# A change to a kernel

A Trainium2 kernel in raw Bass. Each change is traced through the code before it is run; then its result is given, and at the end why.

## The inputs

From the reference program:

~~~python
kernel_name = 'mk_flamingo_gated_d1_seqx_r2_70ffd4'
~~~

The reference program's inputs, by name, type and shape:

~~~text
x: float32 [2, 2048, 512]
ctx_1024: float32 [2, 128, 512]
g_xattn: float32 [1]
g_ffn: float32 [1]
L0_xattn_Wq: float32 [512, 512]
L0_xattn_Wk: float32 [512, 512]
L0_xattn_Wv: float32 [512, 512]
L0_xattn_Wo: float32 [512, 512]
L0_xattn_bq: float32 [512]
L0_xattn_bk: float32 [512]
L0_xattn_bv: float32 [512]
L0_xattn_bo: float32 [512]
L0_ffn_k0: bool [1024, 2048]
L0_ffn_k1: bool [2048, 2048]
L0_ffn_k2: bool [2048, 512]
L0_ffn_s0: float32 []
L0_ffn_s1: float32 []
L0_ffn_s2: float32 []
~~~

## The kernel

This version passes the check below. Parts that the changes do not touch are left out, as marked.

~~~python
from contextlib import ExitStack
import concourse.bass as bass
from concourse import mybir
P = 128
def gated_block_kernel(nc: bass.Bass, x, ctx, g_xattn, g_ffn, Wq, Wk, Wv, Wo, bq, bk, bv, bo,
                       k0, k1, k2, s0, s1, s2, out):
    f32, f16, f8 = mybir.dt.float32, mybir.dt.float16, mybir.dt.float8e5
    u8, u32 = mybir.dt.uint8, mybir.dt.uint32
    ALU = mybir.AluOpType
    ACT = mybir.ActivationFunctionType
    AX = mybir.AxisListType
    TOKENS, D = x.shape
    KEYS_ALL = ctx.shape[0]
    BATCHES = KEYS_ALL // P
    F = k1.shape[0]
    HEAD = 32
    HEADS = D // HEAD
    KT = D // P
    FT = F // P
    G = HEADS // 4
    CHUNK = 256
    TT = CHUNK // P
    CHUNKS = TOKENS // CHUNK
    PER_BATCH = CHUNKS // BATCHES
    U = G * TT
    VW = 2 * HEAD + 2
# ... lines 27 to 36 left out
    PAIRS = FT // 2
# ... lines 38 to 55 left out
    def weave(slot, kind, n, ahead=1):
# ... lines 57 to 72 left out
    for woven_in, later in ((QUERIES, 0), (QUERIES_0, 3)):
        for g in range(G):
            woven_in.setdefault(1 + 2 * g + later, []).extend([(1, ("Q", g)), (1, ("QS", g))])
        for g, slot in enumerate((3 + later, 5 + later, 13, 17)):
            woven_in.setdefault(slot, []).append((1, ("QL", g)))
    QUERIES_0[0] = [(1, (kind, t)) for kind in ("N1", "T1") for t in range(TT)]
    LOOP_ITEMS = [item for where in (QUERIES, WEAVE) for slot in sorted(where) for _, item in where[slot]]
    def woven(s, f):
        items = (QUERIES if f else QUERIES_0).get(s, []) + WEAVE.get(s, [])
        if f == CHUNKS - 2:
            items = [(ahead, item) for ahead, item in items if ahead == 1 and item[0] != "LOAD"]
# ... lines 84 to 98 stand in the diff
        FIRST += first(("PV", k - 2)) if k > 2 else []
# ... lines 100 to 120 stand in the diff
    es = ExitStack()
    with es:
        def sb(name, shape, dt):
            return es.enter_context(nc.sbuf_tensor(name, shape, dt))
        def sem(name):
            return es.enter_context(nc.semaphore(name))
        def pair_of(name):
            return [sem(name + "0"), sem(name + "1")]
        W0 = sb("W0", [P, KT, F], f8)
# ... lines 130 to 134 left out
        V = sb("V", [P, BATCHES, HEADS, VW], f16)
# ... lines 136 to 145 left out
        xT = sb("xT", [P, 2 * KT, CHUNK], f16)
        hT = sb("hT", [P, 2 * KT, CHUNK], f16)
        Qf = sb("Qf", [P, CHUNK], f32)
        Qhl = sb("Qhl", [P, 2, 2, CHUNK], f16)
        Qst = sb("Qst", [P, 2, 4, CHUNK], f16)
        Pf = sb("Pf", [P, 2, 4 * P], f32)
        Phl = sb("Phl", [P, 2, 2, 4 * P], f16)
        PT = sb("PT", [P, 2, 8, P], f16)
# ... lines 154 to 166 left out
        own_head = sb("own_head", [P, 4], f32)
        nmax = sb("nmax", [P, 2, 4], f32)
        rden = sb("rden", [P, 2, 4], f32)
        H0_f = H0[:, :, :, :, :].rearrange("p a i b n -> p (a i b n)").bitcast(f32)
        Wk_f = H0_f[:, 0:KT * D].rearrange("p (k n) -> p k n", k=KT)
        Wo_f = H0_f[:, KT * D:2 * KT * D].rearrange("p (k n) -> p k n", k=KT)
        k0_b = W1[:, :, 4].rearrange("p k i n -> p k (i n)").bitcast(u8)
        Wv_f, Wq_f = (W1[:, q].rearrange("p a i n -> p (a i n)")[:, 0:4 * KT * D].bitcast(f32)
# ... lines 175 to 183 stand in the diff
        Kb = h1[:, :, :, :, :].rearrange("p a b n q -> p (a b n q)").rearrange("p (a k n) -> p a k n", a=2, k=KT)
        bv_b = Phl[:, 0].rearrange("p a n -> p (a n)").bitcast(f32)
        banks = [es.enter_context(nc.psum_tensor(f"bank{n}", [P, 512], f32)) for n in range(8)]
        q_dram = nc.dram_tensor("q_bounce", (G, 2, HEAD, 4, CHUNK), f16, kind="Internal").ap()
        k_dram = nc.dram_tensor("k_bounce", (2, HEAD, KT, 4, BATCHES * P), f16, kind="Internal").ap()
        scalars_in, bq_in, bk_in, bv_in, bo_in, ctx_in, wk_in, wv_in, wq_in, wo_in = (sem(n) for n in (
            "scalars_in", "bq_in", "bk_in", "bv_in", "bo_in", "ctx_in", "wk_in", "wv_in", "wq_in", "wo_in"))
        k0_in, k2_in = sem("k0_in"), sem("k2_in")
        k1_in = [sem(f"k1_in{q}") for q in range(GROUPS)]
        ident_made, ident_zero, v_ones, half_made, masks_made = (
# ... lines 194 to 200 stand in the diff
        wq_hi, wq_lo, wo_hi, wo_lo = sem("wq_hi"), sem("wq_lo"), sem("wo_hi"), sem("wo_lo")
        w0_step, w0_made, w2_made = sem("w0_step"), sem("w0_made"), sem("w2_made")
        w1_signs, w1_made = sem("w1_signs"), [sem(f"w1_made{q}") for q in range(GROUPS)]
        x_loaded, r_copied, out_stored = sem("x_loaded"), sem("r_copied"), sem("out_stored")
        ln_step, ln_mv, ln_var, ln_rstd, n1_ready = (sem(n) for n in (
            "ln_step", "ln_mv", "ln_var", "ln_rstd", "n1_ready"))
        wo_step, wo_mv, wo_var, wo_rstd, n2_ready = (sem(n) for n in (
            "wo_step", "wo_mv", "wo_var", "wo_rstd", "n2_ready"))
        first_turned, first_hi, first_lo = sem("first_turned"), sem("first_hi"), sem("first_lo")
        xs_hi, xs_lo, crossed = sem("xs_hi"), sem("xs_lo"), pair_of("crossed")
        q_done, q_split, q_lo = sem("q_done"), sem("q_split"), sem("q_lo")
        q_kept, q_stacked = pair_of("q_kept"), pair_of("q_stacked")
        s_done, s_max, p_ready, p_hi, p_lo = (sem(n) for n in ("s_done", "s_max", "p_ready", "p_hi", "p_lo"))
        p_turned, p_crossed = sem("p_turned"), pair_of("p_crossed")
        pv_done, recip_done, pv_scaled, attn_ready = (sem(n) for n in (
            "pv_done", "recip_done", "pv_scaled", "attn_ready"))
        wo_done, xb_ready, x1_ready = sem("wo_done"), sem("xb_ready"), sem("x1_ready")
        l0_done, l0_relu, l0_step, l0_t, l0_hi, l0_lo = (sem(n) for n in (
            "l0_done", "l0_relu", "l0_step", "l0_t", "l0_hi", "l0_lo"))
        l1_done, l1_copy, l1_sum, h1_hi, h1_lo = (sem(n) for n in (
            "l1_done", "l1_copy", "l1_sum", "h1_hi", "h1_lo"))
        l2_done, l2_last, out_ready = sem("l2_done"), sem("l2_last"), sem("out_ready")
# ... lines 223 to 237 stand in the diff
        Y_flat, X_flat, R_flat = (b[:, :, :].rearrange("p t d -> p (t d)") for b in (Y, X, R))
        def by_rows(w):
            return w.rearrange("(k p) n -> p k n", p=P)
        def to_all(v, n):
            return v.rearrange("(a n) -> a n", a=1).to_broadcast([P, n])
        k1_rows = k1.rearrange("(k p) (a q n) -> q a p k n", p=P, a=2, q=GROUPS)
        def load_k1(engine, q):
            for a in range(2):
                engine.dma_start(
# ... lines 247 to 249 left out
        def _(sp):
            def load(to, source, semaphore):
                sp.dma_start(to, source).then_inc(semaphore, 16)
# ... lines 253 to 269 left out
            sp.wait_ge(k_lo, BATCHES * KT)
            for a in range(2):
                sp.dma_start(k_dram[a].rearrange("d m j n -> j d m n"), KHL[:, a, :, :]).then_inc(k_kept, 16)
# ... lines 273 to 276 left out
            def attend(item, a):
# ... lines 278 to 298 left out
                if kind == "QL":
                    sp.wait_ge(q_kept[n % 2], nth_sent(a, NG, n, 32))
                    if n >= 2:
                        sp.wait_ge(s_done, nth(a, NU, TT * (n - 2) + TT - 1))
                    else:
                        sp.wait_ge(s_done, nth(a - 1, NU, TT * (n + 2) + TT - 1))
# ... lines 305 to 308 left out
                if kind == "PS":
                    wait_apart(sp, p_lo, nth(a, NU, n))
                    wait_apart(sp, pv_done, nth(a, NU, n - 2))
# ... lines 312 to 323 left out
            for f in range(CHUNKS - 1):
                for s, slot in enumerate(SLOTS):
                    for ahead, item in woven(s, f):
                        attend(item, f + ahead)
                    if f == 0 and slot == ("L2P", GROUPS - 1, 1):
                        sp.wait_ge(v_done, 2 * BATCHES)
# ... lines 330 to 344 left out
        def _(pool):
# ... lines 346 to 353 left out
            pool.memset(V[:, :, :, :], 1.0).then_inc(v_ones, 1)
            def prepare(item):
                kind, n = item
                if kind == "KP":
                    b, m = divmod(n, KT)
                    pool.wait_ge(k_hi, n + 1)
                    pool.tensor_tensor(KHL[:, 1, m, b * P:(b + 1) * P], Kf[n], KHL[:, 0, m, b * P:(b + 1) * P],
# ... lines 361 to 373 stand in the diff
                kind, n = item
                if item == ("LN", TT - 1):
# ... lines 376 to 379 left out
                if kind == "WO":
# ... lines 381 to 390 left out
                if kind == "CT" and a:
                    if n == 0:
                        pool.wait_ge(r_copied, nth(a - 1, 16, 15))
                        pool.wait_ge(n2_ready, nth(a - 1, NT, NT - 1))
# ... lines 395 to 401 stand in the diff
                                       ALU.add).then_inc(attn_ready, 1)
            pool.wait_ge(half_made, 2)
            for a, item in FIRST:
# ... lines 405 to 411 left out
        def _(act):
            def load(to, source, semaphore):
                act.dma_start(to, source).then_inc(semaphore, 16)
# ... lines 415 to 421 left out
            def prepare(item):
                kind, n = item
                if kind == "KP":
                    b, m = divmod(n, KT)
                    act.wait_ge(k_float, n + 1)
                    nc.scalar.activation(KHL[:, 0, m, b * P:(b + 1) * P], Kf[n], ACT.Copy).then_inc(k_hi, 1)
# ... lines 428 to 441 left out
            def exponents(n, a, bank):
                act.wait_ge(s_max, nth(a, NU, n))
                if a == 0 and n >= 2:
                    act.wait_ge(p_turned, n - 1)
                if a:
                    act.wait_ge(p_lo, nth(a, NU, n - 2))
                for j in range(4):
                    last = nc.scalar.activation(
                        Pf[:, n % 2, j * P:(j + 1) * P], bank[:, j * P:(j + 1) * P], ACT.Exp,
                        bias=nmax[:, n % 2, j:j + 1], scale=1.0)
                last.then_inc(p_ready, 1)
            def query_parts(n, a, bank):
# ... lines 454 to 457 left out
                    act.wait_ge(q_kept[n % 2], nth_sent(a - 1, NG, n + 2, 32))
                if a >= 1 and n >= 2:
# ... lines 460 to 468 stand in the diff
                nc.scalar.activation(Qf[:, :], bank[:, 0:CHUNK], ACT.Identity, bias=bq_c[:, n:n + 1],
                                     scale=1 / (XS * WS)).then_inc(q_split, 1)
            def attend_first(item):
# ... lines 472 to 478 stand in the diff
                        act.wait_ge(const_step, 3)
                    to, scale = (hT, h_scale) if kind == "T2" else (xT, XS if kind == "T1" else 1.0)
                    nc.scalar.activation(to[:, 0:KT, n * P:(n + 1) * P], bank.rearrange("p (k n) -> p k n", k=KT),
                                         ACT.Copy, scale=scale).then_inc(first_hi, 1)
                if kind == "QP":
                    query_parts(n, 0, banks[FIRST_BANK["Q", n]])
                if kind == "EX":
                    exponents(n, 0, banks[FIRST_BANK["S", n]])
# ... lines 487 to 492 left out
            def attend(item, a):
                kind, n = item
                bank = banks[LOOP_BANK[item]] if kind in ON_PE else None
                if kind in CUT:
                    k = CUT[kind] + n
                    if kind == "CT":
                        act.wait_ge(attn_ready, nth(a, NU, (G - 1) * TT + n))
# ... lines 500 to 515 left out
                if kind == "PS":
                    act.wait_ge(p_ready, nth(a, NU, n))
                    if a == 1 and n < 2:
                        act.wait_ge(v_lo, BATCHES)
                    if n >= 2:
                        act.wait_ge(p_crossed[n % 2], nth_sent(a, NU, n - 2))
                    elif a >= 2:
                        act.wait_ge(p_crossed[n % 2], nth_sent(a - 1, NU, n + NU - 2))
# ... lines 524 to 611 left out
        def _(dve):
            V_ = nc.vector
            def follow_scalars():
# ... lines 615 to 617 left out
                V_.tensor_scalar(c[:, 4:6], c[:, 2:4], 2.0, -1.0, ALU.mult, ALU.add).then_inc(const_step, 1)
# ... lines 619 to 623 left out
                V_.tensor_tensor(c[:, 11:13], scal[:, 2:4], c[:, 4:6], ALU.mult).then_inc(const_step, 1)
# ... lines 625 to 641 left out
                    .then_inc(const_step, 1)
                dve.wait_ge(const_step, 8)
            def attend_first(item):
# ... lines 645 to 651 stand in the diff
                        scalar=scale, in1=to[:, 0:KT, n * P:(n + 1) * P], op0=ALU.mult, op1=ALU.subtract)\
                        .then_inc(first_lo, 1)
                if kind == "PT":
                    dve.wait_ge(p_hi, n + 1)
                    V_.scalar_tensor_tensor(
# ... lines 657 to 663 stand in the diff
                    V_.reciprocal(rden[:, n % 2, :], v[:, :, 2 * HEAD]).then_inc(recip_done, 1)
                    dve.wait_ge(recip_done, n + 1)
                    V_.tensor_tensor(
                        pvs[:, n % 2, :, :], v[:, :, 0:2 * HEAD],
                        rden[:, n % 2, :].rearrange("p (j o) -> p j o", o=1).to_broadcast([P, 4, 2 * HEAD]),
                        ALU.mult).then_inc(pv_scaled, 1)
                    dve.wait_ge(pv_scaled, n + 1)
                    V_.tensor_tensor(heads, pvs[:, n % 2, :, 0:HEAD], pvs[:, n % 2, :, HEAD:2 * HEAD], ALU.add)\
                        .then_inc(attn_ready, 1)
            def attend(item, a):
                kind, n = item
                first = a == 0
                of = FIRST_BANK if first else LOOP_BANK
                bank = banks[of[item]] if kind in ON_PE else None
                if kind == "LN":
# ... lines 679 to 681 left out
                    if n == TT - 1:
                        wait_apart(dve, ln_step, nth(a, NT, TT - 1))
                        for t in range(TT):
                            last = V_.bn_aggr(mv[:, t, :], stats[:, t, :])
                        last.then_inc(ln_mv, 1)
                if kind == "N1":
                    if n == 0:
                        dve.wait_ge(ln_rstd, a + 1)
                    V_.tensor_scalar(xn[:, n, :], Y[:, n, :], mv[:, n, 0:1], rstd[:, n:n + 1],
                                     ALU.subtract, ALU.mult).then_inc(n1_ready, 1)
                if kind in CUT and not first:
                    k = CUT[kind] + n
                    dve.wait_ge(xs_hi, nth(a - 1, NX, k))
                    if kind == "CT":
                        V_.tensor_tensor(xs[:, k % 2, 1, :], attn[:, n, :], xs[:, k % 2, 0, :], ALU.subtract)\
                            .then_inc(xs_lo, 1)
                    else:
                        V_.scalar_tensor_tensor(
                            out=xs[:, k % 2, 1, :], in0=xn[:, n % 2, :], scalar=XS if kind == "T1" else h_scale,
# ... lines 701 to 707 stand in the diff
                    V_.tensor_reduce(nmax[:, n % 2, :], bank[:, :].rearrange("p (j k) -> p j k", j=4),
                                     AX.X, ALU.max, negate=True).then_inc(s_max, 1)
                if kind == "PS":
                    dve.wait_ge(p_hi, nth(a, NU, n))
                    V_.scalar_tensor_tensor(out=Phl[:, n % 2, 1, :], in0=Pf[:, n % 2, :], scalar=PS,
                                            in1=Phl[:, n % 2, 0, :], op0=ALU.mult, op1=ALU.subtract)\
                        .then_inc(p_lo, 1)
                if kind == "PV" and not first:
                    v = bank[:, :].rearrange("p (j n) -> p j n", j=4)
                    dve.wait_ge(pv_done, nth(a, NU, n))
                    dve.wait_ge(attn_ready, nth(a, NU, n - 2))
                    V_.reciprocal(rden[:, n % 2, :], v[:, :, 2 * HEAD]).then_inc(recip_done, 1)
                    dve.wait_ge(recip_done, nth(a, NU, n))
                    V_.tensor_tensor(
                        pvs[:, n % 2, :, :], v[:, :, 0:2 * HEAD],
                        rden[:, n % 2, :].rearrange("p (j o) -> p j o", o=1).to_broadcast([P, 4, 2 * HEAD]),
                        ALU.mult).then_inc(pv_scaled, 1)
# ... lines 725 to 734 left out
                if kind == "N2":
                    dve.wait_ge(wo_rstd, nth(a, NT, n))
                    V_.tensor_scalar(xn[:, n, :], X[:, n, :], mv2[:, n, 0:1], rstd2[:, n:n + 1],
                                     ALU.subtract, ALU.mult).then_inc(n2_ready, 1)
# ... lines 739 to 754 left out
            def plain_rest(q, half):
                dve.wait_ge(h1_hi, 4 * q + 2 * half + 2)
                V_.scalar_tensor_tensor(out=h1[:, q % 2, 1, 2 * half:2 * half + 2, :],
                                        in0=banks[half][:, :].rearrange("p (j n) -> p j n", j=2), scalar=0.0,
                                        in1=h1[:, q % 2, 0, 2 * half:2 * half + 2, :], op0=ALU.max,
                                        op1=ALU.subtract).then_inc(h1_lo, 2)
            def feed(slot, f):
                kind, n, s = slot
                if kind == "L0":
                    if f:
                        Fi = Fp[:, n % 3]
                        dve.wait_ge(l0_relu, nth(f, NP, n))
                        V_.tensor_tensor(Fi[:, 4:6, :], Fi[:, 1:3, :], Fi[:, 0:1, :].to_broadcast([P, 2, HALF]),
                                         ALU.subtract).then_inc(l0_step, 1)
# ... lines 769 to 771 left out
                        V_.tensor_tensor(Fi[:, 7, :], Fi[:, 3, :], Fi[:, 6, :], ALU.subtract).then_inc(l0_t, 1)
# ... lines 773 to 805 left out
            def prepare(item):
                kind, n = item
                if kind == "CX":
                    dve.wait_ge(ctx_turned, n + 1)
                    V_.tensor_copy(ctxT[:, :, n * P:(n + 1) * P],
                                   banks[FIRST_BANK[item]][:, :].rearrange("p (k n) -> p k n", k=KT))\
                        .then_inc(ctx_taken, 1)
# ... lines 813 to 818 stand in the diff
                if kind == "VP":
                    if n == 0:
                        dve.wait_ge(bv_in, 16)
                    dve.wait_ge(v_done, 2 * n + 2)
                    V_.tensor_tensor(Vf, banks[FIRST_BANK["V", 2 * n]][:, :], bv_b, ALU.add).then_inc(v_float, 1)
                    dve.wait_ge(v_hi, n + 1)
                    V_.scalar_tensor_tensor(
# ... lines 826 to 840 stand in the diff
                                            in1=Wq_hi[:, n, :], op0=ALU.mult, op1=ALU.subtract)\
                        .then_inc(wq_lo, 1)
                if kind == "BO":
                    dve.wait_ge(bo_in, 16)
                    V_.tensor_scalar(bo_b[:, :], bo_b[:, :], tanh_x, None, ALU.mult).then_inc(bo_ready, 1)
                if kind == "CL":
# ... lines 847 to 867 left out
            def weight_step(q, step):
# ... lines 869 to 875 left out
                if step == 1:
                    dve.wait_ge(w1_signs, q + 1)
                    V_.tensor_tensor(Wg[:, A_S3], L11, L21, ALU.subtract, saturate=False).then_inc(made, 1)
                if step == 2:
                    V_.scalar_tensor_tensor(out=Wg[:, A_S1], in0=L21, scalar=-1.0, in1=L22, op0=ALU.mult,
                                            op1=ALU.subtract, saturate=False).then_inc(made, 1)
                if step == 3:
                    dve.wait_ge(made, 1)
                    V_.tensor_tensor(Wg[:, A_S2], L22, Wg[:, A_S3], ALU.subtract, saturate=False).then_inc(made, 1)
                if step == 4:
                    dve.wait_ge(made, 3)
                    dve.wait_ge(l1_done, nth(0, NL1, 7 * q + 6))
                    V_.tensor_tensor(Wg[:, A_S4], L12, Wg[:, A_S2], ALU.subtract, saturate=False).then_inc(made, 1)
# ... lines 889 to 894 left out
            V_.memset(PT[:, 1], 0.0).then_inc(zeros_made, 1)
            V_.memset(own_head[:, :], 0.0).then_inc(head_zero, 1)
            dve.wait_ge(head_zero, 1)
            for j in range(4):
                V_.memset(own_head[j * HEAD:(j + 1) * HEAD, j:j + 1], 1.0).then_inc(head_made, 1)
# ... lines 900 to 920 left out
        def _(pe):
            mm, turn = nc.tensor.matmul, nc.tensor.transpose
# ... lines 923 to 929 stand in the diff
            def turn_four(bank, of, semaphore):
                for k in range(4):
                    last = turn(bank[:, k * P:(k + 1) * P], of(k), ident[:, :])
                last.then_inc(semaphore, 1)
            def begin(item):
                kind, n = item
                if kind == "WARM":
# ... lines 937 to 943 stand in the diff
                before = user_before(FIRST_ITEMS, FIRST_BANK, item)
                if before is not None and not (kind == "V" and n % 2):
                    pe.wait_ge(*released(before, 0))
                if kind == "CX":
# ... lines 948 to 951 left out
                if kind == "K":
                    if n == 0:
                        pe.wait_ge(ctx_taken, BATCHES)
                        pe.wait_ge(wk_in, 16)
                    b, m = divmod(n, KT)
                    for k in range(KT):
                        last = mm(bank[:, 0:P], Wk_f[:, k, m * P:(m + 1) * P], ctxT[:, k, b * P:(b + 1) * P],
                                  start=k == 0, stop=k == KT - 1)
                    last.then_inc(k_done, 1)
                if kind == "V":
                    if n == 0:
                        pe.wait_ge(wv_in, 16)
                    b, half = divmod(n, 2)
                    columns = slice(half * D // 2, (half + 1) * D // 2)
                    for k in range(KT):
                        last = mm(bank[:, columns], ctxT[:, k, b * P:(b + 1) * P], Wv_f[:, k, columns],
                                  start=k == 0, stop=k == KT - 1, skip_group_check=True)
                    last.then_inc(v_done, 1)
                if kind == "T1":
# ... lines 971 to 977 stand in the diff
                    turn_four(bank, lambda k: xn[:, n, k * P:(k + 1) * P], first_turned)
                if kind == "PT":
                    pe.wait_ge(p_ready, n + 1)
                    turn_four(bank, lambda j: Pf[:, n % 2, j * P:(j + 1) * P], p_turned)
# ... lines 982 to 998 stand in the diff
                    if n == 0:
                        pe.wait_ge(v_lo, 1)
                    pe.wait_ge(p_lo, n + 1)
                    weighted(n, bank, 0)
# ... lines 1003 to 1009 stand in the diff
                    w_h, w_l = (w[:, k, n * P:(n + 1) * P] for w in (Wq_hi, Wq_lo))
                    mm(bank[:, 0:CHUNK], w_h, xT[:, k, :], start=k == 0, stop=False)
# ... lines 1012 to 1019 stand in the diff
                    last = mm(o, PT[:, n % 2, 4 + j, :], v, start=False, stop=True)
                last.then_inc(pv_done, 1)
            def projected(n, bank):
                for k in range(KT):
                    c_h, c_l = (xT[:, KT * hl + k, n * P:(n + 1) * P] for hl in range(2))
                    mm(bank[:, :], c_h, Wo_hi[:, k, :], start=k == 0, stop=False)
                    mm(bank[:, :], c_h, Wo_lo[:, k, :], start=False, stop=False)
                    last = mm(bank[:, :], c_l, Wo_hi[:, k, :], start=False, stop=k == KT - 1)
                last.then_inc(wo_done, 1)
            def attend(item, a):
# ... lines 1030 to 1032 left out
                batch = a // PER_BATCH
# ... lines 1034 to 1038 left out
                bank = banks[LOOP_BANK[item]]
                if kind == "Q":
                    if n == 0:
                        pe.wait_ge(crossed[0], nth_sent(a, NX, 0))
# ... lines 1043 to 1049 stand in the diff
                        pe.wait_ge(q_stacked[g % 2], nth_sent(a, NG, g, 32))
                    for j in range(4):
                        last = mm(bank[:, j * P:(j + 1) * P], Qst[:, g % 2, j, t * P:(t + 1) * P],
                                  Kst[:, 4 * g + j, batch, :], start=True, stop=True)
# ... lines 1054 to 1060 stand in the diff
            def plain_product(q, s):
                half, pairs = PLAIN[s]
                if s == 0:
# ... lines 1064 to 1068 left out
                for i in pairs:
                    if q == 0:
                        pe.wait_ge(l0_lo, i + 1)
                    for j in range(2):
                        o = banks[half][:, j * CHUNK:(j + 1) * CHUNK]
                        for b in range(2):
# ... lines 1075 to 1077 left out
                            last = mm(o, w, H0[:, 1, i, 2 * b:2 * b + 2, :], start=False,
                                      stop=i == PAIRS - 1 and b == 1, skip_group_check=True)
                last.then_inc(l1_done, 1)
            def feed(slot, f):
                kind, n, s = slot
                if kind == "L0":
                    if f == 0 and n % 2 == 0:
                        pe.wait_ge(w0_made, n + 2)
                    if n == 0 and f == 0:
                        pe.wait_ge(first_lo, NX)
# ... lines 1088 to 1098 left out
                    for half in range(2):
                        o = banks[n % 3][:, half * CHUNK:(half + 1) * CHUNK]
                        for k in range(KT):
# ... lines 1102 to 1104 left out
                            last = mm(o, w, hT[:, KT + k, :], start=False, stop=k == KT - 1)
                    last.then_inc(l0_done, 1)
# ... lines 1107 to 1109 left out
                if kind == "L1":
# ... lines 1111 to 1129 left out
                    for i in range(PAIRS):
                        if s == P1 and n == 0:
                            pe.wait_ge(l0_lo, nth(f, NP, i))
                        for j in range(2):
                            o = banks[bank][:, j * HALF:(j + 1) * HALF]
                            w = W1[:, n, a_of, i, j * P:(j + 1) * P]
                            first = opens and i == 0 and j == 0
                            mm(o, w, H0[:, 0, i, b_of, :], start=first, stop=False, skip_group_check=True)
                            last = mm(o, w, H0[:, 1, i, b_of, :], start=False, stop=i == PAIRS - 1,
                                      skip_group_check=True)
                    last.then_inc(l1_done, 1)
            def second_feed(q, h, f, once=False):
                if h == 0:
                    wait_apart(pe, h1_lo, nth(f, NH, 4 * q + 3))
                if q == 0 and h == 0 and once:
                    pe.wait_ge(w2_made, 1)
                    pe.wait_ge(v_float, BATCHES)
                if q == 0 and h == 0 and not once:
                    wait_apart(pe, out_ready, nth(f - 1, NT, NT - 1))
                for t in range(TT):
                    for jj in range(2):
# ... lines 1151 to 1153 left out
                        last = mm(banks[3 + t][:, :], lo, w2, start=False,
                                  stop=q == GROUPS - 1 and h == 1 and jj == 1)
                    if q == GROUPS - 1 and h == 1:
                        last.then_inc(l2_last, 1)
                if not (q == GROUPS - 1 and h == 1):
                    last.then_inc(l2_done, 1)
# ... lines 1160 to 1204 left out
~~~

## The check

Each version is built for the chip and then run in the instruction-level simulator with its race detector on. The run must end, and the outputs must be finite and agree with the reference within bounds. A version can fail by a data race, a semaphore race, a deadlock, NaN or inf, wrong values, a read of memory that it has not written, or a refusal by the build. The simulator fills memory that was never written with NaN and refuses most reads of bytes that still belong to an earlier tile. The race detector takes semaphore waits and drains, with what follows from them, as order. Queue order serves between TensorE's matmuls and transposes, except in the row-tile case below; on another engine it does not order a compute instruction's write after an earlier compute instruction's read, whatever the distance. It also counts as data races, when nothing orders them, two engines on one PSUM bank and 32-partition quadrant, reads included; two matmuls from different row tiles of one tiling mode into one bank and quadrant; and two Pool instructions in which different Q7 cores both read or both write the same 16 partitions, the cores being counted from each operand's start partition. A wait on an engine's compute instruction covers its earlier compute instructions. Most reads of SBUF or PSUM bytes last written under another tensor's name are refused, padding included.

## Change 1, to the kernel above

~~~diff
--- before.py
+++ after.py
@@ -84,15 +84,17 @@
         return items
     def first(*items):
         return [(0, (kind, n)) for kind, n in items]
-    FIRST = first(("LN", 0), ("LN", 1), ("N1", 0), ("N1", 1), ("WARM", 14), ("T1", 0), ("T1", 1), ("CQ", 0), ("CQ", 1), ("CQ", 2),
-                  ("CQ", 3), ("CX", 0), ("CX", 1), ("WARM", 6), ("SCALARS", 0), ("Q", 0), ("Q", 1), ("QP", 0), ("QD", 0),
-                  ("K", 0), ("KP", 0), ("QP", 1), ("KM", 0), ("K", 1), ("KP", 1), ("KM", 1), ("QD", 1), ("S", 0))
-    EARLY = {1: first(("KP", 2), ("KM", 2)), 2: first(("QP", 2), ("VP", 0)), 3: first(("KP", 3), ("KM", 3)),
-             4: first(("QP", 3)), 5: first(("KP", 4)), 6: first(("KP", 5)), 7: first(("KP", 6)), 8: first(("KP", 7))}
-    MIDDLE = {0: first(("V", 0), ("K", 2)), 1: first(("V", 1), ("Q", 2)), 2: first(("QD", 2), ("K", 3)),
-              3: first(("Q", 3), ("BO", 0)), 4: first(("QD", 3), ("XB", 0), ("K", 4), ("CO", 0)),
-              5: first(("XB", 1), ("K", 5), ("CL", 0), ("CO", 1)), 6: first(("K", 6), ("CL", 1), ("CO", 2)),
-              7: first(("K", 7), ("CL", 2), ("CO", 3)), 8: first(("CL", 3)), 9: first(("W0", 0))}
+    FIRST = first(("LN", 0), ("LN", 1), ("N1", 0), ("N1", 1), ("WARM", 14), ("T1", 0), ("T1", 1), ("CQ", 0), ("CQ", 1),
+                  ("CQ", 2), ("CQ", 3), ("CX", 0), ("CX", 1), ("WARM", 6), ("SCALARS", 0), ("Q", 0), ("Q", 1),
+                  ("QP", 0), ("QD", 0), ("K", 0), ("KP", 0), ("QP", 1), ("KM", 0), ("K", 1), ("KP", 1), ("KM", 1),
+                  ("QD", 1), ("Q", 2), ("K", 2), ("S", 0))
+    EARLY = {0: first(("QP", 2), ("KP", 2), ("KM", 2), ("QD", 2)),
+             1: first(("QP", 3), ("KP", 3), ("KM", 3), ("QD", 3)), 2: first(("VP", 0)),
+             5: first(("KP", 4)), 6: first(("KP", 5)), 7: first(("KP", 6)), 8: first(("KP", 7))}
+    MIDDLE = {0: first(("Q", 3), ("K", 3), ("V", 0)), 1: first(("V", 1), ("CO", 0)), 2: first(("CO", 1), ("CL", 0)),
+              3: first(("CO", 2), ("CL", 1), ("BO", 0)), 4: first(("K", 4), ("CO", 3), ("CL", 2), ("XB", 0)),
+              5: first(("K", 5), ("CL", 3), ("XB", 1)), 6: first(("K", 6)), 7: first(("K", 7), ("WO", 0)),
+              8: first(("N2", 0)), 9: first(("T2", 0))}
     for k in range(U + 2):
         FIRST += EARLY.get(k, [])
         FIRST += first(*((kind, k + ahead) for kind, ahead in (("S", 1), ("EX", 0)) if 0 <= k + ahead < U))
@@ -100,21 +102,22 @@
         FIRST += MIDDLE.get(k, [])
         FIRST += first(("PT", k - 1)) if 0 <= k - 1 < U else []
         FIRST += first(("PV", 0)) if k == 2 else []
-        FIRST += first(("CT", k - 8)) if k >= 8 else []
-    FIRST += [(1, ("LN", 0)), (1, ("LN", 1))]
-    FIRST += first(("WARM", 5), ("WO", 0), ("WO", 1), ("N2", 0), ("N2", 1), ("V", 2), ("V", 3), ("T2", 0), ("T2", 1),
-                   ("WARM", 7))
+        FIRST += first(("CT", 0)) if k == 5 else []
+    FIRST += first(("CT", 1), ("W0", 0), ("WO", 1)) + [(1, ("LN", 0))] + first(("V", 2), ("V", 3), ("N2", 1))
+    FIRST += [(1, ("LN", 1))] + first(("T2", 1))
     FIRST_ITEMS = [item for a, item in FIRST if a == 0]
     FIRST_FFN = {0: ("W0", 1), 1: ("W0", 2), 3: ("W0", 3), 5: ("VP", 1)}
     LATE_WEIGHTS = ({6: (0, 0), 11: (1, 0), 13: (0, 1), 16: (0, 2), 18: (2, 0), 20: (0, 3), 22: (1, 1), 24: (0, 4),
                      26: (1, 2), 28: (3, 0), 30: (1, 3), 32: (1, 4), 34: (2, 1), 36: (2, 2), 38: (2, 3), 40: (3, 1)},
-                    {11: (2, 4), 15: (3, 2), 19: (3, 3), 23: (3, 4)})
+                    {11: (2, 4), 25: (3, 2), 29: (3, 3), 33: (3, 4)})
+    def unit(n, a):
+        return divmod(n, TT) if a else (n % G, n // G)
     ON_PE = ("Q", "S", "PV", "WO")
     LOOP_BANK = {item: 5 + n % 3 for n, item in enumerate(i for i in LOOP_ITEMS if i[0] in ON_PE)}
-    KIND_BANKS = {"V": (4, 4), "S": (0, 1), "PT": (2, 3), "PV": (4, 5), "T1": (2, 3), "CT": (2, 3), "WO": (0, 1)}
+    KIND_BANKS = {"CX": (4, 5), "V": (4, 4), "S": (0, 1), "PT": (2, 3), "PV": (4, 5), "T1": (2, 3), "CT": (2, 3), "WO": (0, 1)}
     FIRST_BANK = {item: KIND_BANKS[item[0]][item[1] % 2] for item in FIRST_ITEMS if item[0] in KIND_BANKS}
     FIRST_BANK.update((item, 6 + n % 2)
-                      for n, item in enumerate(i for i in FIRST_ITEMS if i[0] in ("CX", "Q", "K", "T2")))
+                      for n, item in enumerate(i for i in FIRST_ITEMS if i[0] in ("Q", "K", "T2")))
     def user_before(items, bank, item):
         before = [i for i in items[:items.index(item)] if bank.get(i) == bank[item]]
         return before[-1] if before else None
@@ -175,9 +178,10 @@
                       .rearrange("p (k n) -> p k n", k=KT) for q in (2, 3))
         k0_a = W0[:, :, :].rearrange("p k n -> p (k n)").bitcast(u8).rearrange("p (k n) -> p k n", k=KT)
         ctx_f = R[:, :, :]
-        ctxT = hT[:, :, :].rearrange("p k n -> p (k n)").bitcast(f32).rearrange("p (k n) -> p k n", k=KT)
+        ctxT = H0_f[:, 2 * KT * D:2 * KT * D + KT * BATCHES * P].rearrange("p (k n) -> p k n", k=KT)
         Qst_f = Qst[:, :, :, :].rearrange("p a j n -> p (a j n)").bitcast(f32)
-        Kf = [Qst_f[:, n * P:(n + 1) * P] for n in range(BATCHES * KT)]
+        Kf = [Qst_f[:, n % KT * P:(n % KT + 1) * P] for n in range(BATCHES * KT)]
+        Qhl_later = Qst[:, 1].rearrange("p j n -> p (j n)").rearrange("p (g a n) -> p g a n", g=2, a=2)
         F_flat = Fp[:, :, :, :].rearrange("p a b n -> p (a b n)")
         KHL = F_flat[:, 0:KT * BATCHES * P].bitcast(f16).rearrange("p (a k n) -> p a k n", a=2, k=KT)
         Vf = Phl[:, 1].rearrange("p a n -> p (a n)").bitcast(f32)
@@ -194,7 +198,7 @@
             sem(n) for n in ("ident_made", "ident_zero", "v_ones", "half_made", "masks_made"))
         const_tanh, const_step, bo_ready = sem("const_tanh"), sem("const_step"), sem("bo_ready")
         ctx_turned, ctx_taken = sem("ctx_turned"), sem("ctx_taken")
-        zeros_made, head_zero, head_made, k_masked, k_masked_0 = (sem(n) for n in ("zeros_made", "head_zero", "head_made", "k_masked", "k_masked_0"))
+        zeros_made, head_zero, head_made, k_masked_hi, k_masked = (sem(n) for n in ("zeros_made", "head_zero", "head_made", "k_masked_hi", "k_masked"))
         k_done, k_float, k_hi, k_lo, k_kept, k_stacked = (sem(n) for n in (
             "k_done", "k_float", "k_hi", "k_lo", "k_kept", "k_stacked"))
         v_done, v_float, v_hi, v_lo = (sem(n) for n in ("v_done", "v_float", "v_hi", "v_lo"))
@@ -223,15 +227,24 @@
         NU, NT, NG, NX = U, TT, G, 3 * TT
         NP, NL1, NC, NH, NL2 = PAIRS, 7 * GROUPS, 3 * GROUPS, 4 * GROUPS, 2 * GROUPS
         CUT = {"T1": 0, "CT": TT, "T2": 2 * TT}
+        FIRST_CUT = {item: n + 1 for n, item in enumerate(i for i in FIRST_ITEMS if i[0] in CUT)}
         def nth(chunk, per_chunk, n):
             return chunk * per_chunk + (n + 1)
         def nth_sent(chunk, per_chunk, n, each=16):
             return ((chunk - 1) * (per_chunk // 2) + (n // 2 + 1)) * each
         tanh_x, tanh_f, _, fin_part, sgn0, _, h_scale, _, _, fin, wo_scale, abs0, abs1 = (
             c[:, n:n + 1] for n in range(13))
+        def query_home(n, a):
+            return Qhl_later[:, n - 2] if a == 0 and n >= 2 else Qhl[:, n % 2]
         def wait_apart(engine, semaphore, value):
             engine.wait_ge(semaphore, value)
             engine.nop(nofuse=True)
+        def mask_keys(engine, n, hl, semaphore):
+            engine.tensor_tensor(
+                Kb[:, hl, n, :].rearrange("p (j k) -> p j k", j=4),
+                KHL[:, hl, n, 0:P].rearrange("p (o k) -> p o k", o=1).to_broadcast([P, 4, P]),
+                own_head[:, :].rearrange("p (j o) -> p j o", o=1).to_broadcast([P, 4, P]),
+                ALU.mult).then_inc(semaphore, 1)
         block = es.enter_context(nc.Block())
         x_v = x.rearrange("(c p t) d -> c p (t d)", p=P, t=TT)
         out_v = out.rearrange("(c p t) d -> c p (t d)", p=P, t=TT)
@@ -361,13 +374,7 @@
                                        ALU.subtract).then_inc(k_lo, 1)
                 if kind == "KM" and n:
                     pool.wait_ge(head_made, 4)
-                    pool.wait_ge(k_lo, n + 1)
-                    for hl in range(2):
-                        pool.tensor_tensor(
-                            Kb[:, hl, n, :].rearrange("p (j k) -> p j k", j=4),
-                            KHL[:, hl, n, 0:P].rearrange("p (o k) -> p o k", o=1).to_broadcast([P, 4, P]),
-                            own_head[:, :].rearrange("p (j o) -> p j o", o=1).to_broadcast([P, 4, P]),
-                            ALU.mult).then_inc(k_masked, 1)
+                    mask_keys(pool, n, 0, k_masked_hi)
             def add_bias(a, t):
                 pool.tensor_tensor(X[:, t, :], Y[:, t, :], bo_b[:, :], ALU.add).then_inc(xb_ready, 1)
             def attend(item, a):
@@ -395,7 +402,7 @@
                         pool.wait_ge(x_loaded, nth(a, 16, 15))
                     add_bias(a, n)
                 if kind == "PV" and a:
-                    g, t = divmod(n, TT)
+                    g, t = unit(n, a)
                     pool.wait_ge(pv_scaled, nth(a, NU, n))
                     heads = attn[:, t, g * P:(g + 1) * P].rearrange("p (j d) -> p j d", j=4)
                     pool.tensor_tensor(heads, pvs[:, n % 2, :, 0:HEAD], pvs[:, n % 2, :, HEAD:2 * HEAD],
@@ -460,9 +467,7 @@
                     act.wait_ge(q_kept[n % 2], nth_sent(a, NG, n - 2, 32))
                 if a == 1 and n < 2:
                     act.wait_ge(s_done, nth(0, NU, TT * (n + 2) + TT - 1))
-                if a == 0 and n >= 2:
-                    act.wait_ge(s_done, nth(0, NU, TT * (n - 2) + TT - 1))
-                nc.scalar.activation(Qhl[:, n % 2, 0, :], bank[:, 0:CHUNK], ACT.Identity,
+                nc.scalar.activation(query_home(n, a)[:, 0, :], bank[:, 0:CHUNK], ACT.Identity,
                                      bias=bq_c[:, n:n + 1], scale=1 / (XS * WS))
                 if a or n:
                     act.wait_ge(q_lo, nth(a, NG, n - 1))
@@ -472,7 +477,7 @@
                 kind, n = item
                 bank = banks[FIRST_BANK[item]] if item in FIRST_BANK else None
                 if kind in CUT:
-                    act.wait_ge(first_turned, CUT[kind] + n + 1)
+                    act.wait_ge(first_turned, FIRST_CUT[item])
                     if kind == "CT":
                         act.wait_ge(q_done, NG)
                     if kind == "T2":
@@ -645,7 +650,7 @@
                 kind, n = item
                 bank = banks[FIRST_BANK[item]] if item in FIRST_BANK else None
                 if kind in CUT:
-                    dve.wait_ge(first_hi, CUT[kind] + n + 1)
+                    dve.wait_ge(first_hi, FIRST_CUT[item])
                     to, scale = (hT, h_scale) if kind == "T2" else (xT, XS if kind == "T1" else 1.0)
                     V_.scalar_tensor_tensor(
                         out=to[:, KT:2 * KT, n * P:(n + 1) * P], in0=bank.rearrange("p (k n) -> p k n", k=KT),
@@ -657,7 +662,7 @@
                         out=PT[:, n % 2, 4:8, :], in0=bank.rearrange("p (j n) -> p j n", j=4), scalar=PS,
                         in1=PT[:, n % 2, 0:4, :], op0=ALU.mult, op1=ALU.subtract).then_inc(p_lo, 1)
                 if kind == "PV":
-                    g, t = divmod(n, TT)
+                    g, t = unit(n, 0)
                     v = bank.rearrange("p (j n) -> p j n", j=4)
                     heads = attn[:, t, g * P:(g + 1) * P].rearrange("p (j d) -> p j d", j=4)
                     dve.wait_ge(pv_done, n + 1)
@@ -701,7 +706,7 @@
                             in1=xs[:, k % 2, 0, :], op0=ALU.mult, op1=ALU.subtract).then_inc(xs_lo, 1)
                 if kind == ("QD" if first else "Q"):
                     dve.wait_ge(q_split, nth(a, NG, n))
-                    V_.tensor_tensor(Qhl[:, n % 2, 1, :], Qf[:, :], Qhl[:, n % 2, 0, :], ALU.subtract)\
+                    V_.tensor_tensor(query_home(n, a)[:, 1, :], Qf[:, :], query_home(n, a)[:, 0, :], ALU.subtract)\
                         .then_inc(q_lo, 1)
                 if kind == "S":
                     dve.wait_ge(s_done, nth(a, NU, n))
@@ -813,6 +818,8 @@
                 if kind == "KP":
                     if n == 0:
                         dve.wait_ge(bk_in, 16)
+                    if n >= KT:
+                        dve.wait_ge(k_lo, n - KT + 1)
                     dve.wait_ge(k_done, n + 1)
                     V_.tensor_scalar(Kf[n], banks[FIRST_BANK["K", n]][:, 0:P], bk_c[:, n % KT:n % KT + 1], SCALE,
                                      ALU.add, ALU.mult).then_inc(k_float, 1)
@@ -826,15 +833,13 @@
                         out=V[:, n, :, HEAD:2 * HEAD], in0=Vf.rearrange("p (h d) -> p h d", h=HEADS),
                         scalar=VS, in1=V[:, n, :, 0:HEAD], op0=ALU.mult, op1=ALU.subtract)\
                         .then_inc(v_lo, 1)
-                if kind == "KM" and n == 0:
+                if kind == "KM":
                     dve.wait_ge(head_made, 4)
-                    for hl in range(2):
-                        dve.wait_ge(k_lo if hl else k_hi, 1)
-                        V_.tensor_tensor(
-                            Kb[:, hl, 0, :].rearrange("p (j k) -> p j k", j=4),
-                            KHL[:, hl, 0, 0:P].rearrange("p (o k) -> p o k", o=1).to_broadcast([P, 4, P]),
-                            own_head[:, :].rearrange("p (j o) -> p j o", o=1).to_broadcast([P, 4, P]),
-                            ALU.mult).then_inc(k_masked_0, 1)
+                    if n == 0:
+                        dve.wait_ge(k_hi, 1)
+                        mask_keys(V_, 0, 0, k_masked)
+                    dve.wait_ge(k_lo, n + 1)
+                    mask_keys(V_, n, 1, k_masked)
                 if kind == "CQ":
                     dve.wait_ge(wq_hi, n + 1)
                     V_.scalar_tensor_tensor(out=Wq_lo[:, n, :], in0=Wq_f[:, n, :], scalar=WS,
@@ -923,7 +928,7 @@
             def released(item, a):
                 kind, n = item
                 if kind in CUT:
-                    return first_lo, CUT[kind] + n + 1
+                    return first_lo, FIRST_CUT[item]
                 return {"CX": (ctx_taken, n + 1), "K": (k_float, n + 1), "V": (v_float, n // 2 + 1), "PT": (p_lo, n + 1),
                         "Q": (q_split, nth(a, NG, n)), "S": (p_ready, nth(a, NU, n)),
                         "PV": (pv_scaled, nth(a, NU, n)), "WO": (x1_ready, nth(a, NT, n))}[kind]
@@ -937,7 +942,7 @@
                     pe.wait_ge(zeros_made, 1)
                     idle = PT[:, 1].rearrange("p a n -> p (a n)")
                     for _ in range(n):
-                        mm(banks[5][:, :], idle[:, 0:P], idle[:, 0:4 * P], start=True, stop=True)
+                        mm(banks[1][:, :], idle[:, 0:P], idle[:, 0:4 * P], start=True, stop=True)
                 if item not in FIRST_BANK:
                     return
                 bank = banks[FIRST_BANK[item]]
@@ -971,7 +976,7 @@
                     pe.wait_ge(n1_ready, n + 1)
                     turn_four(bank, lambda k: xn[:, n, k * P:(k + 1) * P], first_turned)
                 if kind == "CT":
-                    pe.wait_ge(attn_ready, (G - 1) * TT + n + 1)
+                    pe.wait_ge(attn_ready, G * (n + 1))
                     turn_four(bank, lambda k: attn[:, n, k * P:(k + 1) * P], first_turned)
                 if kind == "T2":
                     pe.wait_ge(n2_ready, n + 1)
@@ -982,17 +987,16 @@
                 if kind == "Q":
                     if n == 0:
                         pe.wait_ge(wq_lo, KT)
-                        pe.wait_ge(first_lo, CUT["T1"] + TT)
+                        pe.wait_ge(first_lo, FIRST_CUT["T1", TT - 1])
                     queries(n, bank)
                 if kind == "S":
-                    g, t = divmod(n, TT)
+                    g, t = unit(n, 0)
                     pe.wait_ge(q_lo, g + 1)
-                    if g == 0:
-                        pe.wait_ge(k_masked_0, 2)
-                    else:
-                        pe.wait_ge(k_masked, 2 * g)
+                    pe.wait_ge(k_masked, g + 2)
+                    if g > 0:
+                        pe.wait_ge(k_masked_hi, g)
                     for i, (hl_q, hl_k) in enumerate(((0, 0), (1, 0), (0, 1), (1, 1))):
-                        last = mm(bank[:, :], Qhl[:, g % 2, hl_q, t * P:(t + 1) * P], Kb[:, hl_k, g, :],
+                        last = mm(bank[:, :], query_home(g, 0)[:, hl_q, t * P:(t + 1) * P], Kb[:, hl_k, g, :],
                                   start=i == 0, stop=i == 3)
                     last.then_inc(s_done, 1)
                 if kind == "PV":
@@ -1003,7 +1007,7 @@
                 if kind == "WO":
                     if n == 0:
                         pe.wait_ge(wo_lo, KT)
-                    pe.wait_ge(first_lo, CUT["CT"] + n + 1)
+                    pe.wait_ge(first_lo, FIRST_CUT["CT", n])
                     projected(n, bank)
             def queries(n, bank):
                 for k in range(KT):
@@ -1012,8 +1016,9 @@
                     mm(bank[:, 0:CHUNK], w_h, xT[:, KT + k, :], start=False, stop=False)
                     last = mm(bank[:, 0:CHUNK], w_l, xT[:, k, :], start=False, stop=k == KT - 1)
                 last.then_inc(q_done, 1)
-            def weighted(n, bank, batch):
-                g, t = divmod(n, TT)
+            def weighted(n, bank, a):
+                batch = a // PER_BATCH
+                g, t = unit(n, a)
                 for j in range(4):
                     o, v = bank[:, j * P:j * P + VW - 1], V[:, batch, 4 * g + j, 0:VW - 1]
                     mm(o, PT[:, n % 2, j, :], v, start=True, stop=False)
@@ -1043,7 +1048,7 @@
                         pe.wait_ge(crossed[1], nth_sent(a, NX, 1))
                     queries(n, bank)
                 if kind == "S":
-                    g, t = divmod(n, TT)
+                    g, t = unit(n, a)
                     if n == 0 and a == 1:
                         pe.wait_ge(k_stacked, 64)
                     if t == 0:
@@ -1054,7 +1059,7 @@
                     last.then_inc(s_done, 1)
                 if kind == "PV":
                     pe.wait_ge(p_crossed[n % 2], nth_sent(a, NU, n))
-                    weighted(n, bank, batch)
+                    weighted(n, bank, a)
                 if kind == "WO":
                     pe.wait_ge(crossed[n % 2], nth_sent(a, NX, TT + n))
                     projected(n, bank)
~~~

### Trace

1. Hunks in order.
 - Schedule: `FIRST`, `EARLY`, `MIDDLE` reordered. `CT 0` moves to k=5, `WO 0`/`N2 0`/`T2 0` to k=7/8/9, two WARMs are dropped, and three f=1 weight steps move later.
 - `unit` added. `CX` goes to banks 4/5; Q, K, T2 alternate 6/7.
 - `ctxT` moves from hT to H0, `Kf` has KT slots, and `Qhl_later` is on `Qst[:, 1]`.
 - Semaphores `k_masked_hi` and `k_masked`.
 - `FIRST_CUT`, `query_home`, `mask_keys`.
 - Pool masks only the hi key part; pool PV uses `unit`.
 - ACT loses an `s_done` wait and its cut waits are renumbered.
 - DVE: cuts, PV, QD, a new `k_lo` wait, and KM.
 - PE: `released`, WARM bank 1, CT/Q/S/WO waits, `weighted` taking `a`.

2. Sizes. Bank and view shapes give D=512, KT=4, G=4, TT=2, U=8, BATCHES=2. `Qst` is [P,2,4,256] f16, so `Qst_f` has 1024 floats. `Kf` slots 0..3 cover floats 0..511, which is exactly `Qst[:, 0]`. `Qhl_later` covers the 1024 f16 of `Qst[:, 1]`, viewed g=2, a=2, n=256. They are disjoint and under one tensor name.

3. `ctxT` takes H0 floats 4096..5119, after Wk_f and Wo_f. H0's declaration is left out. Its uses show 2 parts and PAIRS=8 (if F=2048) of HALF=128 columns, with at least 4 b entries; the Strassen sums make 7 likely, giving 7168 floats. Is it overwritten too early? The last readers are V 2 and V 3 on PE. The first H0 results come from L0 products later on PE, and `l0_done` covers earlier PE instructions. hT is now free for T2 0 at k=9, before V 2.

4. Kf reuse. KP 4 rewrites slot 0. Its readers are ACT (`k_hi`) and Pool (`k_lo`), Pool having waited `k_hi`. `dve.wait_ge(k_lo, n - KT + 1)` gives 1 for n=4 and 4 for n=7, which closes both reads.

5. Removed `s_done` wait for QP 2 and 3. They now write `Qhl_later[:, 0]` and `[:, 1]`, untouched before. The next writer of `Qst[:, 1]` is QL 1 at a=1, waiting `s_done` nth(0,8,7)=8, so all first scores are done. QL 0 writes `Qst[:, 0]` after SP's `k_lo` 8. At a=1, QP 0 rewrites Qhl slot 0 after s_done 6. With `unit`, g=0 is S 0 and S 4, count 5, so covered. QP 1 waits 8.

6. Masks. DVE increments `k_masked` twice in KM 0 and once in each later KM: 2, 3, 4, 5. S of group g waits g+2, matching. Pool's hi masks give `k_masked_hi` 1..3, and S waits g. Pool lost `k_lo`, but now reads only KHL hi, written by ACT, and Pool's own KP n waited `k_hi, n + 1`. DVE reads lo after `k_lo, n + 1`. All operands are SBUF.

7. PE order at the start: T1 0,1; CX 0,1; Q 0,1; K 0,1; Q 2; K 2; S 0; then k=0: S 1, Q 3, K 3, V 0; k=1: S 2, V 1, PT 0; k=2: S 3, PT 1, PV 0. Could it stall? K 1 in bank 7 waits q_split 2. ACT's QP 1 follows KP 0, which needs only K 0, and its Qf write needs QD 0, already ahead on DVE. DVE's KP 2, KM 2, QD 2 need K 2, ACT's KP 2 and QP 2, Pool's KP 2; none depends on a later DVE item. S 2 needs q_lo 3 and masks 4, both from k=0 items. S 3 needs KP 3/KM 3/QD 3 at k=1, fed by Q 3 and K 3 issued at k=0. No cycle.

8. Banks 6/7: Q0 6, Q1 7, K0 6, K1 7, Q2 6, K2 7, Q3 6, K3 7, K4 6, K5 7, K6 6, K7 7, T2 0 6, T2 1 7. K 4 waits q_split 4; K 6 waits k_float 5 (KP 4 at k=5); T2 0 waits k_float 7 (KP 6 at k=7). Each is issued earlier on its engine.

9. Banks 4/5: V 0 follows CX 0 (`ctx_taken` 1). V 1 skips the wait but shares with V 0 only, and DVE reads after v_done 2. PV 0 waits v_float 1, from VP 0 at k=2 start. PV 1 waits ctx_taken 2. V 2 follows PV 6, pv_scaled 7. WARM in bank 1 precedes S 1 on the same engine, with no other reader.

10. Banks 2/3: PT 4 then CT 0 in bank 2 at k=5 (p_lo 5), then PT 6 waits first_lo 3. CT 1 waits p_lo 8. Banks 0/1: WO 0 follows S 6, p_ready 7, given by EX 6 at k=6; WO 1 follows S 7.

11. Cut counts. The FIRST order is T1 0, T1 1, CT 0, T2 0, CT 1, T2 1, so `FIRST_CUT` is 1..6. ACT, DVE and PE walk the same list, so counts match on each; L0's `first_lo, NX` remains 6.

12. CT 0 needs `attn_ready` 4. Units 0..3 are t=0, g=0..3, so attn[:, 0] is complete, and PV 3 precedes CT 0 at k=5 on both PE and DVE. ACT overwrites xT after q_done 4; Q 3 was at k=0. WO 0 reads columns 0..127, CT 1 writes 128..255. CT 1 waits 8.

13. WO 0 at k=7: wo_lo 4 needs CL 3 at k=5, with CO 3 at k=4. XB 0 is at k=4, after BO at k=3. N2 0 waits wo_rstd 1; its chain comes from WO 0 items one round earlier. It writes xn[:, 0], whose T1 0 reader ended before DVE's earlier `first_hi` wait.

14. rden/pvs reuse in the first PVs: PV n's write to pvs against the add of n-2. PV n-1's wait on its own `recip_done` covers that earlier DVE read.

15. LN for chunk 1 now comes after WO 0. Whether its statistics buffer is shared is left out; mv/mv2 and rstd/rstd2 are separate. Items stay in order on Pool: WO 1 before LN 1, so N2 1 is served.

16. f=1 steps (3,2), (3,3), (3,4) at slots 25, 29, 33. Does PE need them before DVE gets there? With 8 L0 slots and 7 products per group, group 3 starts at slot 29 or later, and at about 33 to 35 with the L2 slots between. The exact PE wait is left out. The order of steps is kept, so `made` 1 and 3 still hold. This remains a small deadlock risk.

17. Weighed up: no fault found. The riskiest new access is Kf/`Qhl_later` sharing Qst with the a=1 stack load, closed by the `s_done` 8 and `k_lo` waits. The unseen f=1 weight waits and hidden H0 extent leave some doubt. The forecast is a pass.

Verdict before the run: it passes the check (chance of passing: 85 in 100).

### Result

The version passed the check.

## Why change 1 passed

A near version failed with a data race:

~~~text
RaceCondition: Single-core race (core 0)
READ(xT) without proper synchronization with prior op WRITE(xT) which is DVE instruction #102, but this READ is only synchronized with DVE instructions through #101.
Prior Instruction I-5902 : DVE TensorScalarPtr wait:S[first_hi]>=4 out=[dt.float16@xT_set+1152:[[2048, 128], [256, 4], [1, 128]]] in=[dt.float32@bank3_set:[[512, 128], [1, 512]], 1, dt.float16@xT_set+128:[[2048, 128], [256, 4], [1, 128]]] op0=AluOpType.mult reverse0=False op1=AluOpType.subtract reverse1=False apply_transpose=False is_tensor_scalar_addr=False is_scalar_tensor_tensor=True is_tensor_tensor_scan=False negate_second_output=False  update:S[first_lo]++1
[cut]
~~~

From that version to this one:

~~~diff
--- before.py
+++ after.py
@@ -228,4 +228,5 @@
         NP, NL1, NC, NH, NL2 = PAIRS, 7 * GROUPS, 3 * GROUPS, 4 * GROUPS, 2 * GROUPS
         CUT = {"T1": 0, "CT": TT, "T2": 2 * TT}
+        FIRST_CUT = {item: n + 1 for n, item in enumerate(i for i in FIRST_ITEMS if i[0] in CUT)}
         def nth(chunk, per_chunk, n):
             return chunk * per_chunk + (n + 1)
@@ -477,5 +478,5 @@
                 bank = banks[FIRST_BANK[item]] if item in FIRST_BANK else None
                 if kind in CUT:
-                    act.wait_ge(first_turned, CUT[kind] + n + 1)
+                    act.wait_ge(first_turned, FIRST_CUT[item])
                     if kind == "CT":
                         act.wait_ge(q_done, NG)
@@ -650,5 +651,5 @@
                 bank = banks[FIRST_BANK[item]] if item in FIRST_BANK else None
                 if kind in CUT:
-                    dve.wait_ge(first_hi, CUT[kind] + n + 1)
+                    dve.wait_ge(first_hi, FIRST_CUT[item])
                     to, scale = (hT, h_scale) if kind == "T2" else (xT, XS if kind == "T1" else 1.0)
                     V_.scalar_tensor_tensor(
@@ -928,5 +929,5 @@
                 kind, n = item
                 if kind in CUT:
-                    return first_lo, CUT[kind] + n + 1
+                    return first_lo, FIRST_CUT[item]
                 return {"CX": (ctx_taken, n + 1), "K": (k_float, n + 1), "V": (v_float, n // 2 + 1), "PT": (p_lo, n + 1),
                         "Q": (q_split, nth(a, NG, n)), "S": (p_ready, nth(a, NU, n)),
@@ -987,5 +988,5 @@
                     if n == 0:
                         pe.wait_ge(wq_lo, KT)
-                        pe.wait_ge(first_lo, CUT["T1"] + TT)
+                        pe.wait_ge(first_lo, FIRST_CUT["T1", TT - 1])
                     queries(n, bank)
                 if kind == "S":
@@ -1007,5 +1008,5 @@
                     if n == 0:
                         pe.wait_ge(wo_lo, KT)
-                    pe.wait_ge(first_lo, CUT["CT"] + n + 1)
+                    pe.wait_ge(first_lo, FIRST_CUT["CT", n])
                     projected(n, bank)
             def queries(n, bank):
~~~

The place most likely to break is the renumbering of the cut counts. Change 1 issues the cuts as T1 0, T1 1, CT 0, T2 0, CT 1, T2 1, so `CUT[kind] + n + 1` no longer gives an item's place in the queue. CT 1 is fifth but `CUT` gives 4; T2 0 is fourth but `CUT` gives 5.

`FIRST_CUT` is built from `FIRST_ITEMS` itself and is used in the ACT, DVE and PE waits, so each wait names its own item. In the kernel before the change the order was T1, CT, T2, so both numberings agreed.

The near version keeps the `CUT` numbering. Its message names a DVE write to `xT` at offset 1152 (1024 + 128), with bank 3 as input and `wait:S[first_hi]>=4`: the low part of CT 1, whose increment of `first_lo` is the fifth. The reader is not named. It is likely WO 1, whose `first_lo` wait for `CUT["CT"] + n + 1` = 4 is met by T2 0, one DVE instruction short, as "only synchronized with DVE instructions through #101" says.

The deciding rule comes from the code and the message: where all increments of a semaphore come from one engine's compute instructions, as those of `first_lo` do from DVE's, a semaphore count covers the increments in the order in which they are issued. The chip was not run.

The trace in hindsight. The forecast was right. Step 11 decided it: it lists the six cuts in issue order and gives `FIRST_CUT` 1 to 6. Steps 10 and 12 add the bank reuse, the `attn_ready` counts of 4 and 8, and the column split of `xT`. Step 3 guessed the extent of H0, step 15 rested on left-out statistics buffers, and step 16 on the left-out PE wait for the late weights. The pass settles these doubts for the simulator: no deadlock, and no refused or unordered access.

To carry over. When a schedule change interleaves kinds of item that share one counting semaphore, recount each wait by the item's place in the new issue order, on the engines that wait and in the bank-release table.
